# A change to a kernel

A Trainium2 kernel in raw Bass. Each change is traced through the code before it is run; then its result is given, and at the end why.

## The inputs

From the reference program:

~~~python
kernel_name = 'mk_gnn_preln_d4_gnn_r32_9e9c52'
~~~

The reference program's inputs, by name, type and shape:

~~~text
x: float32 [3125, 32]
src: int32 [103125]
dst: int32 [103125]
edge_attr_2: float32 [103125, 2]
edge_attr_3: float32 [103125, 3]
L0_gnn_w: float32 [4, 32, 32]
L0_gnn_fc_w: float32 [1, 64]
L0_gnn_fc_b: float32 [1]
L0_gnn_bias: float32 [32]
L1_gnn_W1_l: float32 [32, 64]
L1_gnn_b1: float32 [64]
L1_gnn_W1_r: float32 [32, 64]
L1_gnn_W2_l: float32 [64, 32]
L1_gnn_b2: float32 [32]
L1_gnn_W2_r: float32 [64, 32]
L2_gnn_g: float32 [32, 96]
L2_gnn_mu: float32 [3, 2]
L2_gnn_sigma: float32 [3, 2]
L2_gnn_root: float32 [32, 32]
L2_gnn_bias: float32 [32]
L3_gnn_stn1_w: float32 [125, 1, 64]
L3_gnn_stn1_b: float32 [64]
L3_gnn_stn2_w: float32 [125, 64, 64]
L3_gnn_stn2_b: float32 [64]
L3_gnn_stn3_w: float32 [64, 64]
L3_gnn_stn3_b: float32 [64]
L3_gnn_stn4_w: float32 [64, 3]
L3_gnn_stn4_b: float32 [3]
L3_gnn_conv_w: float32 [125, 32, 32]
L3_gnn_conv_b: float32 [32]
~~~

## The kernel

This version passes the check below. Parts that the changes do not touch are left out, as marked.

~~~python
from contextlib import ExitStack
import concourse.bass as bass
from concourse import mybir
F32 = mybir.dt.float32
I32 = mybir.dt.int32
BF16 = mybir.dt.bfloat16
ALU = mybir.AluOpType
ACT = mybir.ActivationFunctionType
AX = mybir.AxisListType
P = 128
N = 3125
E = 103125
# ... lines 13 to 432 left out
def stage_spread(nc, g, name, rows, width, marks, to, scattered=None, by_word=False):
    o = g.R
    per = o.chunks // P
    with ExitStack() as c:
# ... lines 437 to 446 left out
        goes_on_t, held_t, before = sb("goes_on_t", [width, P]), sb("held_t", [width, P + 1]), sb("before", [P, width])
        ps_ends, ps_goes_on, ps_before = ps("ps_ends", [width, P]), ps("ps_goes_on", [width, P]), ps("ps_before", [P, width])
        here = scattered is None
# ... lines 450 to 497 left out
def stage_collect(nc, g, name, o, sums, to, ahead=None):
    got = rows_sem(nc, f"{name}_got")
    with nc.Block() as block:
# ... lines 501 to 503 left out
        if ahead is not None:
# ... lines 505 to 507 left out
def stage_dense(nc, g, name, src, k, width, dst, weight_parts, collect=None):
# ... lines 509 to 514 left out
    with ExitStack() as c:
# ... lines 516 to 523 left out
        with nc.Block() as block:
            if collect is not None:
# ... lines 526 to 660 left out
def stage_attention_spline(nc, g, weights, sums64):
# ... lines 662 to 664 left out
    with ExitStack() as c:
# ... lines 666 to 670 left out
        near = [sb(f"near{b}", [P, C8]) for b in two]
# ... lines 672 to 708 left out
        with nc.Block() as block:
            @block.sync
            def _(sp):
                def load_rec(n, b):
                    sp.dma_start(rec[b][:], rec_v[:, bass.ds(n * TB, TB), :]).then_inc(rec_in[b], 16)
                def load_near(n, b):
                    sp.dma_start(near[b][:], g.near_rows[bass.ds(n * P, P), :]).then_inc(near_in[b], 16)
# ... lines 716 to 808 left out
            def _(dve):
# ... lines 810 to 837 left out
                def one(n, b, turn, first=False, second=False):
                    dve.wait_ge(turned, n + 2)
                    dve.wait_ge(near_in[b], turn * 16 + 16)
                    ch.step(nc.vector.tensor_add(score[:], ps_far, near[b][:].unsqueeze(2).to_broadcast([P, C8, S])))
# ... lines 842 to 866 left out
                join(o.blocks - 1, (o.blocks - 1) % 2, False)
                sl.scan(dve, ch, o.blocks - 1)
            @block.scalar
            def _(act):
                sl.begin_scalar(act)
                act.sem_inc(copied, 1)
                act.sem_inc(probs, 1)
                act.sem_inc(rows_copied, 1)
                for b in two:
                    act.sem_inc(top_out[b], 16)
                    act.sem_inc(rows_out[b], 16)
                def store_rows(n, b, turn):
                    act.wait_ge(rows_turned, n + 2)
                    act.wait_ge(rows_out[b], turn * 16 + 16)
                    nc.scalar.copy(rows[b][:], ps_rows).then_inc(rows_copied, 1)
                    act.wait_ge(rows_copied, n + 2)
                    act.dma_start(g.att_sums[bass.ds(n * V, V), :].rearrange("(q p) w -> p q w", p=P), rows[b][:]).then_inc(rows_out[b], 16)
                def one(n, b, turn, first=False):
                    act.wait_ge(far_in[b], turn * (16 * TB) + 16 * TB)
                    act.wait_ge(turned, n + 1)
                    nc.scalar.copy(term[:], far[b][:, :, F + 1:F + 5]).then_inc(terms, 1)
                    act.wait_ge(shifts, n + 2)
                    act.wait_ge(turned_back, n + 1)
                    nc.scalar.activation(prob[:], shifted[:].rearrange("p c s -> p (c s)"), ACT.Exp).then_inc(probs, 1)
                    act.dma_start(g.top[bass.ds(n * P, P), :], top[b][:]).then_inc(top_out[b], 16)
                    act.wait_ge(summed, n + 2)
                    if not first:
                        act.wait_ge(scanned, n)
                    for k in two:
                        half = slice(k * (TB // 2), (k + 1) * (TB // 2))
                        last = nc.scalar.copy(sums[:, :, half, :].rearrange("f h t c -> f t h c"), ps_sum[k])
                    last.then_inc(copied, 1)
                    for k, exponent in enumerate((line[b], fade[b])):
                        act.wait_ge(differences, n * 2 + (k + 1))
                        nc.scalar.activation(exponent, exponent, ACT.Exp).then_inc(exps, 1)
                    if not first:
                        store_rows(n - 1, 1 - b, turn + (b - 1))
                    sl.copy_products(act, n)
                    if not first:
                        sl.store_rows(act, n - 1)
                one(0, 0, 0, first=True)
                one(1, 1, 0)
                with act.Fori(1, o.pairs) as i:
                    for b in two:
                        one(i * 2 + b, b, i)
                if o.odd:
                    one(o.blocks - 1, 0, o.pairs)
                store_rows(o.blocks - 1, (o.blocks - 1) % 2, (o.blocks - 1) // 2)
                sl.store_rows(act, o.blocks - 1)
                sl.end_scalar(act)
                for b in two:
                    act.wait_ge(rows_out[b], 16 * o.turns[b] + 16)
                    act.wait_ge(top_out[b], 16 * o.turns[b] + 16)
def stage_attention_mean(nc, g, got, normed):
    with ExitStack() as c:
        weight = c.enter_context(nc.sbuf_tensor("am_weight", [P, NB, 4], F32))
        steps = new_sem(nc, c, "am_steps")
        with nc.Block() as block:
            @block.vector
            def _(dve):
                ch = Chain(dve, steps)
                v = got[:].rearrange("p b (h f) -> p b h f", f=F + 1)
                ch.step(nc.vector.tensor_scalar(weight[:], v[:, :, :, F], 1e-30, None, ALU.max))
                ch.step(nc.vector.reciprocal(weight[:], weight[:]))
                ch.step(nc.vector.scalar_tensor_tensor(weight[:], g.degree[g.R.key][:, 0:NB].unsqueeze(2).to_broadcast([P, NB, 4]), 1.0,
                                                       weight[:], ALU.min, ALU.mult))
                ch.step(nc.vector.tensor_mul(normed[:].rearrange("p b (h f) -> p b h f", f=F), v[:, :, :, 0:F],
                                             weight[:].unsqueeze(3).to_broadcast([P, NB, 4, F])))
class Spline:
    def __init__(self, nc, c, g, name, fin, fout, sums, near=None, shared=None):
        o = g.R
        self.nc, self.g, self.o, self.fin, self.fout, self.sums = nc, g, o, fin, fout, sums
        self.near, self.shared = near, shared
        self.C8, self.V = o.per_tile, o.vb
        self.G = P // fout if fin > 1 else 1
        self.RG = 2 if shared is not None else 1
        self.CR, self.KR = self.C8 // self.RG, P // self.RG
        self.M = self.G * fout
        self.K, self.J = (125, fin) if fin > 1 else (25, 5)
        self.parts = self.V // P
# ... lines 947 to 953 stand in the diff
        sb = lambda nm, shape, dt=F32: c.enter_context(nc.sbuf_tensor(f"{name}_{nm}", shape, dt))
        sem = lambda nm: new_sem(nc, c, f"{name}_{nm}")
        K, J, C8, V = self.K, self.J, self.C8, self.V
        self.w = sb("w", [K, J, fout])
        if shared is None:
            self.rec = [sb(f"rec{b}", [P, TB, o.words], I32) for b in range(self.bufs)]
            self.far, self.col = [sb(f"far{b}", [P, TB, width]) for b in range(self.bufs)], 0
            self.loaded, self.loads = [sem(f"loaded{b}") for b in range(self.bufs)], 16 * (1 + (near is not None))
        else:
            self.rec, self.far, self.col, self.loaded, self.loads = shared
        self.shift = [sb(f"shift{b}", [C8, TB, 3]) for b in range(self.bufs)] if near is not None else []
        self.keep = sb("keep", [self.M, V])
        self.pos = sb("pos", [P, TB, 3])
        self.up, self.down = sb("up", [P, TB * 3, 5]), sb("down", [P, TB * 3, 5])
        self.pair = sb("pair", [P, TB, 25]) if fin > 1 else None
        self.basis = [sb(f"basis{k}", [P, self.HT, K]) for k in range(2)]
        self.third = sb("third", [P, TB, 5]) if fin == 1 else None
        self.lows, self.highs, self.floor, self.roof = (sb(n, [P, 5]) for n in ("lows", "highs", "floor", "roof"))
        self.spread_to = [sb(f"spread{k}", [P, self.XT, J, self.CR]) for k in range(2 if fin > 1 else 1)]
        self.mask = sb("mask", [P, self.CR]) if self.RG > 1 else o.mask
        self.outer = sb("outer", [K, J, V])
        self.run, self.carry = sb("run", [self.M, V]), sb("carry", [self.M, 1])
        self.fold = sb("fold", [self.M, fout])
        self.rows = sb("rows", [P, self.parts, fout])
        if near is not None:
            self.gathered = [rows_sem(nc, f"{name}_gathered{b}") for b in range(self.bufs)]
        self.const, self.keep_in, self.out = sem("const"), sem("keep_in"), sem("out")
        self.shifts, self.positions, self.bases, self.spreads = sem("shifts"), sem("positions"), sem("bases"), sem("spreads")
        self.products, self.outers, self.made, self.scanned = sem("products"), sem("outers"), sem("made"), sem("scanned")
        self.turned, self.copied, self.seen = sem("turned"), sem("copied"), sem("seen")
        self.rec_v = o.rec.rearrange("(p t) w -> p t w", p=P)
        self.keep_v = o.keep.rearrange("(a v) -> a v", a=1)
    def banks(self, c, name):
        ps = lambda nm, shape: c.enter_context(self.nc.psum_tensor(f"{name}_{nm}", shape, F32))
        if self.fin > 1:
            self.ps_outer = [[ps(f"ps_outer{k}{r}", [self.K, self.BT, self.fin, self.CR]) for r in range(self.RG)] for k in range(3)]
        else:
            self.bank = 512 // (self.J * self.C8)
            self.ps_outer = [ps(f"ps_outer{k}", [self.K, min(self.bank, TB - t), self.J, self.C8])
                             for k, t in enumerate(range(0, TB, self.bank))]
        self.ps_out = ps("ps_out", [self.M, self.V])
        self.ps_by_chunk = ps("ps_by_chunk", [P, self.parts, self.fout])
        if self.near is not None:
            self.ps_shift = ps("ps_shift", [P, TB, 3])
    def begin_sync(self, sp, weights):
        sp.dma_start(self.w[:], weights).then_inc(self.const, 16)
    def load(self, sp, m, b):
        sp.dma_start(self.rec[b][:], self.rec_v[:, bass.ds(m * TB, TB), :]).then_inc(self.loaded[b], 16)
        if self.near is not None:
            sp.dma_start(self.shift[b][:], self.near[bass.ds(m * self.V, self.V), :].rearrange("(t c) d -> c t d", c=self.C8)).then_inc(self.loaded[b], 16)
    def begin_vector(self, dve, ch):
        nc = self.nc
        ends = 3.0e38
        for k, (lo, hi) in enumerate(((ends, 0.0), (-ends, 0.0), (0.0, 0.0), (0.0, -ends), (0.0, ends))):
            nc.vector.memset(self.lows[:, k:k + 1], float(k - 1))
            nc.vector.memset(self.highs[:, k:k + 1], float(k + 1))
            nc.vector.memset(self.floor[:, k:k + 1], lo)
            nc.vector.memset(self.roof[:, k:k + 1], hi)
        ch.step(nc.vector.memset(self.carry[:], 0.0))
        ch.step(nc.vector.tensor_copy(self.fold[:], self.g.ident[0:self.M, 0:self.fout]))
        for k in range(1, self.G):
            ch.step(nc.vector.tensor_add(self.fold[:], self.fold[:], self.g.ident[0:self.M, k * self.fout:(k + 1) * self.fout]))
        if self.RG > 1:
            ch.step(nc.vector.tensor_copy(self.mask[:], self.o.mask[:, 0:self.CR]))
            for r in range(1, self.RG):
                ch.step(nc.vector.tensor_add(self.mask[:], self.mask[:], self.o.mask[:, r * self.CR:(r + 1) * self.CR]))
        dve.sem_inc(self.scanned, 1)
        dve.sem_inc(self.positions, 1)
        dve.sem_inc(self.spreads, 1)
    def points(self, dve, ch, m, b, turn, first=False):
        nc, far = self.nc, self.far[b]
        dve.wait_ge(self.loaded[b], turn * self.loads + self.loads)
        pseudo = self.rec[b][:, :, 1:4].bitcast(F32)
        if self.near is not None:
            dve.wait_ge(self.shifts, m + 1)
            dve.wait_ge(self.gathered[b], turn * (16 * TB) + 16 * TB)
            ch.step(nc.vector.tensor_add(self.pos[:], pseudo, far[:, :, self.fin:self.fin + 3]))
            nc.vector.tensor_sub(self.pos[:], self.pos[:], self.ps_shift[:]).then_inc(self.positions, 1)
            dve.wait_ge(self.positions, m + 2)
            ch.step(nc.vector.tensor_scalar(self.pos[:], self.pos[:], 0.0, 1.0, ALU.max, ALU.min))
            ch.step(nc.vector.tensor_scalar(self.pos[:], self.pos[:], 4.0, None, ALU.mult))
        else:
            ch.step(nc.vector.tensor_scalar(self.pos[:], pseudo, 4.0, None, ALU.mult))
            if self.shared is not None:
# ... lines 1038 to 1093 left out
    def outer_products(self, pe, m, third=None):
        ring = len(self.ps_outer)
        for t in range(TB):
# ... lines 1097 to 1102 left out
            if third is not None and t == 2 * self.BT:
# ... lines 1104 to 1117 left out
    def through_weights(self, pe, m):
        pe.wait_ge(self.outers, m + 2 if self.fin == 1 else m * self.copies + (self.copies + 1))
        pe.wait_ge(self.scanned, m + 1)
        if self.shared is not None:
# ... lines 1122 to 1137 left out
    def load_marks(self, act, m):
        act.dma_start(self.keep[:], self.keep_v[:, bass.ds(m * self.V, self.V)].to_broadcast([self.M, self.V])).then_inc(self.keep_in, 16)
    def begin_scalar(self, act):
        self.load_marks(act, 0)
        act.sem_inc(self.outers, 1)
        act.sem_inc(self.copied, 1)
        act.sem_inc(self.out, 16)
    def copy_products(self, act, m):
        act.wait_ge(self.made, m + 1)
        if self.fin == 1:
            act.wait_ge(self.products, m * TB + (TB + 1))
            for k, bank in enumerate(self.ps_outer):
                cols = slice(k * self.bank * self.C8, (k * self.bank + bank.shape[1]) * self.C8)
                last = self.nc.scalar.copy(self.outer[:, :, cols].rearrange("k f (t c) -> k t f c", c=self.C8), bank[:])
            last.then_inc(self.outers, 1)
            return
        for q in range(TB // self.BT):
            act.wait_ge(self.products, m * TB + (q * self.BT + self.BT + 1))
            cols = slice(q * self.BT * self.C8, (q + 1) * self.BT * self.C8)
            to = self.outer[:, :, cols].rearrange("k f (t r c) -> k t f r c", r=self.RG, c=self.CR)
            for r in range(self.RG):
                self.nc.scalar.copy(to[:, :, :, r, :], self.ps_outer[q % len(self.ps_outer)][r][:]).then_inc(self.outers, 1)
    def store_rows(self, act, m):
        act.wait_ge(self.turned, m + 2)
        act.wait_ge(self.out, m * 16 + 16)
        self.nc.scalar.copy(self.rows[:], self.ps_by_chunk[:]).then_inc(self.copied, 1)
        act.wait_ge(self.copied, m + 2)
        act.dma_start(self.sums[bass.ds(m * self.V, self.V), :].rearrange("(q p) w -> p q w", p=P), self.rows[:]).then_inc(self.out, 16)
        self.load_marks(act, m + 1)
    def end_scalar(self, act):
        act.wait_ge(self.out, 16 * self.o.blocks + 16)
        act.wait_ge(self.keep_in, 16 * self.o.blocks + 16)
def stage_spline_gathered(nc, g, name, weights, fin, fout, sums, table, near):
    with ExitStack() as c:
        sl = Spline(nc, c, g, name, fin, fout, sums, near=near)
        sl.banks(c, name)
        steps, taken = new_sem(nc, c, f"{name}_steps"), new_sem(nc, c, f"{name}_taken")
        o, ring = g.R, range(sl.bufs)
        R = sl.bufs
        turns, rest = divmod(o.blocks, R)
        with nc.Block() as block:
            @block.sync
            def _(sp):
                sl.begin_sync(sp, weights)
                for b in ring:
                    sl.load(sp, b, b)
                with sp.Fori(1, turns) as i:
                    for b in ring:
                        sp.wait_ge(sl.spreads, i * (R * sl.XS) + ((b - R + 1) * sl.XS + 1))
                        sl.load(sp, i * R + b, b)
                for n in range(turns * R, o.blocks):
                    sp.wait_ge(sl.spreads, (n - R + 1) * sl.XS + 1)
                    sl.load(sp, n, n % R)
            @block.gpsimd
            def _(pool):
                def gather(i, b):
                    pool.wait_ge(sl.loaded[b], i * sl.loads + sl.loads)
                    pool.sem_inc(taken, 1)
                    for t in range(TB):
                        pool.indirect_dma_start(out=sl.far[b][:, t, :], out_offset=None, in_=table[:, :],
                                                in_offset=bass.IndirectOffsetOnAxis(ap=sl.rec[b][:, t, 0:1], axis=0)).then_inc(sl.gathered[b], 16)
                with pool.Fori(0, turns) as i:
                    for b in ring:
                        gather(i, b)
                for n in range(turns * R, o.blocks):
                    gather(n // R, n % R)
            @block.vector
            def _(dve):
                ch = Chain(dve, steps)
                first, rest_of = range(2), range(2, sl.XS)
                sl.begin_vector(dve, ch)
                sl.points(dve, ch, 0, 0, 0, first=True)
                sl.spread(dve, 0, 0, range(sl.XS))
                sl.points(dve, ch, 1, 1, 0)
                sl.spread(dve, 1, 1, first)
                sl.scan(dve, ch, 0)
                sl.spread(dve, 1, 1, rest_of)
                def following(n, b, turn):
                    sl.points(dve, ch, n, b, turn)
                    sl.spread(dve, n, b, first)
                    sl.scan(dve, ch, n - 1)
                    sl.spread(dve, n, b, rest_of)
                following(2, 2, 0)
                with dve.Fori(1, turns) as i:
                    ch.restart()
                    for b in ring:
                        following(i * R + b, b, i)
                ch.restart()
                for n in range(turns * R, o.blocks):
                    following(n, n % R, n // R)
                sl.scan(dve, ch, o.blocks - 1)
            @block.tensor
            def _(pe):
                sl.begin_tensor(pe)
                sl.near_shifts(pe, 0, 0, 0)
                def step(n, nxt, turn):
                    sl.outer_products(pe, n)
                    if nxt is not None:
                        sl.near_shifts(pe, n + 1, nxt, turn)
                    sl.through_weights(pe, n)
                    sl.turn(pe, n)
                step(0, 1, 0)
                with pe.Fori(0, turns - 1) as i:
                    for b in ring:
                        step(i * R + (b + 1), (b + 2) % R, i + (b + 2) // R)
                for n in range((turns - 1) * R + 1, o.blocks):
                    step(n, (n + 1) % R if n + 1 < o.blocks else None, (n + 1) // R)
            @block.scalar
            def _(act):
                sl.begin_scalar(act)
                with act.Fori(0, o.blocks) as n:
                    sl.copy_products(act, n)
                    sl.store_rows(act, n)
                sl.end_scalar(act)
def stage_spline_ones(nc, g, name, weights, fin, fout, sums, scattered):
    with ExitStack() as c:
        sl = Spline(nc, c, g, name, fin, fout, sums)
        sl.banks(c, name)
        steps, near_made = new_sem(nc, c, f"{name}_steps"), new_sem(nc, c, f"{name}_near_made")
        o, two = g.R, range(2)
        first, rest = range(min(2, sl.XS)), range(2, sl.XS)
        with nc.Block() as block:
            @block.gpsimd
            def _(pool):
                pool.wait_ge(near_made, 1)
                scatter_rows(pool, o, g.near, g.near_marks, scattered)
            @block.sync
            def _(sp):
                sl.begin_sync(sp, weights)
                for b in two:
                    sl.load(sp, b, b)
                def next_load(n, b):
                    sp.wait_ge(sl.spreads, (n - 1) * sl.XS + 1)
                    sl.load(sp, n, b)
                with sp.Fori(1, o.pairs) as i:
                    for b in two:
                        next_load(i * 2 + b, b)
                if o.odd:
                    next_load(o.blocks - 1, 0)
            @block.vector
            def _(dve):
                ch = Chain(dve, steps)
                def following(n, b, turn):
                    sl.points(dve, ch, n, b, turn)
                    sl.spread(dve, n, b, first)
                    sl.scan(dve, ch, n - 1)
                    sl.spread(dve, n, b, rest)
                nc.vector.tensor_copy(g.near[:, :, 4], g.node_id[:])
                nc.vector.tensor_scalar(g.near[:, :, 0:4], g.att[:, :, 0:4], g.fc_b[:], None, ALU.add).then_inc(near_made, 1)
                sl.begin_vector(dve, ch)
                sl.points(dve, ch, 0, 0, 0, first=True)
                sl.spread(dve, 0, 0, range(sl.XS))
                following(1, 1, 0)
                with dve.Fori(1, o.pairs) as i:
                    ch.restart()
                    for b in two:
                        following(i * 2 + b, b, i)
                ch.restart()
                if o.odd:
                    following(o.blocks - 1, 0, o.pairs)
                sl.scan(dve, ch, o.blocks - 1)
            @block.tensor
            def _(pe):
                sl.begin_tensor(pe)
                sl.outer_products(pe, 0)
                sl.through_weights(pe, 0)
# ... lines 1304 to 1460 left out
def stage_neighbours(nc, g, name, table, to, beside=None, degree=None, held=(), collect=None, scatter=None):
# ... lines 1462 to 1470 left out
    with ExitStack() as c:
# ... lines 1472 to 1487 left out
        extra = beside(c) if beside is not None else None
        collected = rows_sem(nc, f"{name}_collected") if collect is not None else None
        with nc.Block() as block:
            @block.gpsimd
            def _(pool):
# ... lines 1493 to 1496 left out
                if collect is not None:
                    collect_rows(pool, *collect, collected)
                if scatter is not None:
# ... lines 1500 to 1509 left out
            def _(dve):
# ... lines 1511 to 1534 left out
                for k, (at, end) in enumerate(((0, per_fold), (per_fold, NB))):
# ... lines 1536 to 1538 left out
                    if degree is not None:
                        ch.put(nc.vector.tensor_copy(degree[:, at:end], of[:, :, F]))
                ch.wait()
                if degree is not None:
# ... lines 1543 to 1759 left out
def stage_nodes(nc, g, name, rows, work, stores=(), collect=None, ahead=None):
    with ExitStack() as c:
# ... lines 1762 to 1766 left out
        with nc.Block() as block:
            if collect is not None:
# ... lines 1769 to 1773 left out
            def _(sp):
                if ahead is not None:
# ... lines 1776 to 1795 left out
def layers(nc, g, ins, out):
# ... lines 1797 to 1810 left out
    with c:
        g.near, g.fc_b = sb("l0_near", [P, NB, 5]), sb("l0_fc_b", [P, 1])
# ... lines 1813 to 1818 left out
        stage_spread(nc, g, "s_near", g.near, 5, g.near_marks, g.near_chunk, scattered=near_out, by_word=True)
# ... lines 1820 to 1960 left out
        g.ident, g.below, g.before = sb("ident", [P, P]), sb("below", [P, P]), sb("before", [P, P])
# ... lines 1962 to 2009 left out
~~~

## The check

Each version is built for the chip and then run in the instruction-level simulator with its race detector on. The run must end, and the outputs must be finite and agree with the reference within bounds. A version can fail by a data race, a semaphore race, a deadlock, NaN or inf, wrong values, a read of memory that it has not written, or a refusal by the build. The simulator fills memory that was never written with NaN and refuses most reads of bytes that still belong to an earlier tile. The race detector takes semaphore waits and drains, with what follows from them, as order. Queue order serves between TensorE's matmuls and transposes, except in the row-tile case below; on another engine it does not order a compute instruction's write after an earlier compute instruction's read, whatever the distance. It also counts as data races, when nothing orders them, two engines on one PSUM bank and 32-partition quadrant, reads included; two matmuls from different row tiles of one tiling mode into one bank and quadrant; and two Pool instructions in which different Q7 cores both read or both write the same 16 partitions, the cores being counted from each operand's start partition. A wait on an engine's compute instruction covers its earlier compute instructions. Most reads of SBUF or PSUM bytes last written under another tensor's name are refused, padding included.

## Change 1, to the kernel above

~~~diff
--- before.py
+++ after.py
@@ -947,7 +947,7 @@
         self.XT = 4 if fin > 1 else TB
         self.XS = TB // self.XT
         self.HT = TB // 2
-        self.bufs = 3 if near is not None else 2
+        self.bufs = 4 if near is not None else 2
         self.BT = 512 // (fin * self.CR) if fin > 1 else 1
         self.copies = TB // self.BT * self.RG
         width = fin + 3 if near is not None else fin
~~~

### Trace

1. The diff has one hunk. `self.bufs = 4 if near is not None else 2` replaces 3. It touches, for a Spline with `near`: the lists `rec`, `far`, `shift`, the semaphores `loaded` and `gathered`, and, through `R = sl.bufs` in `stage_spline_gathered`, `ring`, `turns` and every index made from R. PSUM shapes do not depend on `bufs`.

2. Space: does the fourth slot fit? It adds one `rec` [P, TB, words], one `far` [P, TB, fin+3] and one `shift` [C8, TB, 3], plus two semaphores. TB, `words` and the other allocations are in lines left out, so no total can be formed; each item is a small per-partition strip. No refusal follows from the printed lines.

3. Sync. `for b in ring: sl.load(sp, b, b)` loads blocks 0, 1, 2, 3 into slots 0 to 3. Then trip i=1 waits `i * (R * sl.XS) + ((b - R + 1) * sl.XS + 1)`. With R=4: b=0 gives 4XS−3XS+1 = XS+1, b=1 gives 2XS+1, b=2 gives 3XS+1, b=3 gives 4XS+1. `spreads` starts at 1 from `begin_vector`, so XS+1 means block 0 is spread. Block 4 overwrites slot 0 after block 0 has been consumed. Sync scales correctly with R.

4. Pool. `gather(i, b)` waits `i * sl.loads + sl.loads` on `loaded[b]` and fires `gathered[b]` 16·TB per turn. In turn 0 it gathers blocks 0 to 3; in turn 1 block 4 into `far[0]` after the second load of slot 0. Each slot has its own semaphores, and the count matches `turn * (16 * TB) + 16 * TB` in `points`. This closes.

5. Tensor. `near_shifts(0)`, `step(0, 1, 0)`, then `Fori(0, turns - 1)`, i=0: b=0 gives step(1, 2, 0); b=1 gives step(2, 3, 0); b=2 gives step(3, 0, 1); b=3 gives step(4, 1, 1). Next trip starts at step(5, 2, 1). The tail starts at (turns−1)·4+1, the block after the last trip. Every block 0, 1, 2, 3, 4 … is walked once. This also scales.

6. Scalar. `Fori(0, o.blocks)` walks every block and is independent of R.

7. Vector: does its prologue cover a ring of four? It is written out: `sl.points(dve, ch, 0, 0, 0, first=True)`, `sl.points(dve, ch, 1, 1, 0)`, `following(2, 2, 0)`. Then `with dve.Fori(1, turns) as i` begins with `following(i * R + b, b, i)` at i=1, b=0, which is n = 4. With R=3 that was n=3, directly after 2. With R=4 the sequence is 0, 1, 2, 4, 5, 6, 7 …; block 3 has no `points` and no `spread`. Scans run 0, 1, then 3, so scan 2 is missing as well.

8. Values at that place. After `following(2, 2, 0)`: `spreads` = 3XS+1, `positions` = 4, scans 0 and 1 done, `scanned` = 3 (taking one increment per scan, as `through_weights` counts). Vector enters points(4): `loaded[0]` reaches 2·loads, then `dve.wait_ge(self.shifts, m + 1)` needs 5.

9. Who raises `shifts` to 5? `near_shifts(pe, 4)` in step(3), issued after `outer_products(pe, 3)`. Step(2) passes: its spreads exist, and `through_weights(2)` needs `scanned` ≥ 3, which holds. Outer products of block 3 consume block 3's spread, whose count would carry `spreads` to 4XS+1; the wait itself lies in lines 1097 to 1117, left out. Vector would add those XS only after `shifts` reaches 5. That is a cycle: TensorE waits for spreads past 3XS+1, Vector waits for shifts 5.

10. Does the verdict hang on the unseen wait? Printed lines give a second shortage. `through_weights(m)` waits `scanned` ≥ m+1, and Vector makes one scan fewer than there are blocks. Likewise `spreads` ends XS short of what the last blocks count. Even if block 3 slipped past, the later counts could not all be met, and scalar's `made`/`products` waits hang on TensorE.

11. Could a race be met earlier? Until the stop, slots 0 to 2 behave as in a ring of three, and slot 3 is only loaded, gathered and read by the shift matmul. Block 4's load is ordered behind block 0's spread (step 3). No earlier conflict shows.

12. Weighing: the skipped block 3 is certain on every schedule, and stops Vector and TensorE on each other in the first trip of the loop. Space refusal is only a remote chance. The forecast is a hang.

Verdict before the run: it deadlocks (chance of passing: 2 in 100).

### Result

The version deadlocked.

~~~text
DeadlockException: Deadlock detected!
simulate(): machine quiescent with 5 timeline(s) still parked — deadlock:
  Core 0: PE waits for DVE, DVE waits for PE.
  The program has branches, so an instruction said to be still to come may never run.
  Core 0: PE is stuck at I-11673 (EventSemaphore, just before kernel.py:1136): p_3_scanned (Sem105) is 3 and must be >= 4. DVE I-10955 (TensorScalarPtr, kernel.py:1081) would add 1, but comes 20 instructions after I-12851, where DVE is stuck; 5 more instructions would add to it.
  Core 0: DVE is stuck at I-12851 (FusedRegOps, just before kernel.py:1030): p_3_shifts (Sem124) is 4 and must be >= 5. PE I-11479 (Matmult, kernel.py:1092) adds 1 on each pass of its loop, and PE is stuck in that loop at I-11673; 6 more instructions would add to it.
  Core 0: ACT is stuck at I-12876 (FusedRegOps, just before kernel.py:1163): p_3_turned (Sem106) is 3 and must be >= 4. PE I-11522 (Matmult, kernel.py:1136) adds 1 on each pass of its loop, and PE is stuck in that loop at I-11673; 7 more instructions would add to it.
  Core 0: PL is stuck at I-10531 (EventSemaphore, just before kernel.py:1197): p_3_loaded3 (Sem251) is 32 and must be >= 64. SP I-10212 (DMACopy, kernel.py:1001) would add 16, but comes 1 instruction after I-12846, where SP is stuck; 1 more instruction would add to it.
  Core 0: SP is stuck at I-12846 (FusedRegOps, just before kernel.py:1001): p_3_spreads (Sem109) is 25 and must be >= 33. DVE I-10944 (TensorTensor, kernel.py:1074) would add 1, but comes 16 instructions after I-12851, where DVE is stuck; 39 more instructions would add to it.
~~~

## Trying a fix

Step 7 found it: Vector's prologue skips block 3 and scan 2. Hence `p_3_scanned` stays 3 of 4 on PE, likely in `turn` of block 2, before `near_shifts` of block 4 can raise `p_3_shifts` from 4 to 5. The prologue must run through block R − 1.

~~~diff
--- before.py
+++ after.py
@@ -1218,5 +1218,6 @@
                     sl.scan(dve, ch, n - 1)
                     sl.spread(dve, n, b, rest_of)
-                following(2, 2, 0)
+                for b in range(2, R):
+                    following(b, b, 0)
                 with dve.Fori(1, turns) as i:
                     ch.restart()
~~~

Vector now walks blocks 0 to 3 before its loop starts at block 4, and scans 0, 1, 2, 3 follow without a gap. That matches the order on TensorE and the loads, whose counts already follow R. The build accepted four slots. What remains is a left-out line that fits only three slots, or a race first reached in the loop or the tail; both look unlikely. Chance of passing: 93 in 100.

The patched version passed the check.

The run confirms that running the vector prologue through block R − 1 closes the deadlock and that no second fault stood behind it under the check; the patched version was not run on a chip. The patch cures the fault: block 3 gets its work, the four slots stay, and nothing is given up. Placing PE's stop in `turn` remains a reading of left-out lines, marked likely. No printed line shows another place to mend.

## Why change 1 failed

A wait whose count is not yet met needs an increment that the incrementing engine can still reach; the rule comes from code and message. Before the change, R = 3 made the loop's first block the one right after the prologue's last, so no scan was missing at the seam. A chip would hang too; the Trainium skill, in "Debugging Trainium Hangs", names unsatisfiable semaphore waits as a cause of hangs (not run there).

The trace in hindsight. The forecast was right. Step 7 decided it.

Step 9 is false in "Step(2) passes" and "TensorE waits for spreads past 3XS+1": PE waits for `scanned` 4 at 3, likely in `turn` of block 2. `shifts` at 4 shows that `near_shifts` for block 4 never ran. The step leaned on left-out waits in `outer_products` and overlooked `turn`, also left out.

Step 10 is false in "Printed lines give a second shortage" as far as it rests on `through_weights`: one start plus blocks − 1 scans is exactly `o.blocks`, the last m + 1. What stopped the run is order: the next scan stands behind the vector wait.

The result settles step 2's space doubt, since the build succeeded, and confirms step 8's counts: `spreads` 25 is 3XS+1 with XS = 8, and `scanned` is 3. The patched version's pass bears out steps 3 to 6, which found that the other engines follow R or are independent of it.

To carry over. When a ring's depth changes, check that each engine's hand-unrolled prologue ends exactly where its loop, indexed by the new depth, begins. Count the block-by-block increments across that seam.
